# Retuned engine schedule: query max-subtraction for the first sequence moved from GpSimd to VectorE, first key product split, last y-statistics chunk split, tail reordered

A Trainium2 kernel in raw Bass, reviewed for correctness before it was run.

## The reference

~~~python
import numpy as np
import jax
import jax.numpy as jnp
def _softmax(x, axis=-1):
    return jax.nn.softmax(x, axis=axis)
def _gelu(x):
    return jax.nn.gelu(x, approximate=True)
def _silu(x):
    return jax.nn.silu(x)
def _sigmoid(x):
    return jax.nn.sigmoid(x)
def _layernorm(x, axis=-1, eps=1e-05):
    m = jnp.mean(x, axis=axis, keepdims=True)
    v = jnp.var(x, axis=axis, keepdims=True)
    return (x - m) / jnp.sqrt(v + eps)
def _scatter_add(tgt, idx, src, axis=0):
    return tgt.at[idx].add(src)
def _segment_sum(src, seg, n):
    return jax.ops.segment_sum(src, seg, n)
kernel_name = 'mk_cond_seq_d1_seqx_r2_9059db'
def setup_inputs(seed: int=0):
    np.random.seed(seed)
    _w = jnp.asarray
    def _rec_inputs():
        import jax
        import jax.numpy as jnp
        _rk = jax.random.key(seed)
        x = 7.22e-05 + 1 * jax.random.normal(jax.random.fold_in(_rk, 1), (2, 2048, 512), jnp.float32)
        _lenS = 2048 - jax.random.randint(jax.random.fold_in(_rk, 7), (2,), 0, max(1, 2048 // 4) + 1, jnp.int32)
        _lenS2 = 2048 - jax.random.randint(jax.random.fold_in(_rk, 8), (2,), 0, max(1, 2048 // 4) + 1, jnp.int32)
        cond_2048 = 0.00782532 + 1.00527 * jax.random.normal(jax.random.fold_in(_rk, 11), (2, 1024), jnp.float32)
        _validS = jnp.arange(2048)[None, :] < _lenS[:, None]
        _validS2 = jnp.arange(2048)[None, :] < _lenS2[:, None]
        _causal = jnp.tril(jnp.ones((2048, 2048), dtype=bool))
        mask_BxSx1_fk1 = jnp.where(jnp.ones((2, 2048, 1), dtype=bool), 1.0, 0.0).astype(jnp.float32)
        return (x, cond_2048, mask_BxSx1_fk1)
    x, cond_2048, mask_BxSx1_fk1 = _rec_inputs()
    def _L0_cond_setup():
        import jax, jax.numpy as jnp
        import numpy as np
        B, T, D, H, TE = (4, 1024, 512, 8, 1024)
        EPS = 1e-05
        def _ln(x, w, b):
            m = jnp.mean(x, axis=-1, keepdims=True)
            v = jnp.mean((x - m) ** 2, axis=-1, keepdims=True)
            return (x - m) * jax.lax.rsqrt(v + EPS) * w + b
        key = jax.random.key(seed)
        ks = jax.random.split(key, 16)
        s = 0.02
        inp = {'x': jax.random.normal(ks[0], (B, T, D), jnp.float32), 'emb': jax.random.normal(ks[1], (B, TE), jnp.float32), 'src_mask': (jax.random.uniform(ks[2], (B, T, 1)) > 0.2).astype(jnp.float32), 'num_head': H, 'ln_w': jnp.ones((D,), jnp.float32), 'ln_b': jnp.zeros((D,), jnp.float32), 'Wq': jax.random.normal(ks[3], (D, D), jnp.float32) * s, 'bq': jnp.zeros((D,), jnp.float32), 'Wk': jax.random.normal(ks[4], (D, D), jnp.float32) * s, 'bk': jnp.zeros((D,), jnp.float32), 'Wv': jax.random.normal(ks[5], (D, D), jnp.float32) * s, 'bv': jnp.zeros((D,), jnp.float32), 'W_emb': jax.random.normal(ks[6], (TE, 2 * D), jnp.float32) * s, 'b_emb': jnp.zeros((2 * D,), jnp.float32), 'ln2_w': jnp.ones((D,), jnp.float32), 'ln2_b': jnp.zeros((D,), jnp.float32), 'W_out': jax.random.normal(ks[7], (D, D), jnp.float32) * s, 'b_out': jnp.zeros((D,), jnp.float32)}
        return inp
    _L0_cond_all = _L0_cond_setup()
    _L0_cond_in = {k: v for k, v in _L0_cond_all.items() if k in ('ln_w', 'ln_b', 'Wq', 'bq', 'Wk', 'bk', 'Wv', 'bv', 'W_emb', 'b_emb', 'ln2_w', 'ln2_b', 'W_out', 'b_out')}
    del _L0_cond_all
    return {'x': x, 'cond_2048': cond_2048, 'mask_BxSx1_fk1': mask_BxSx1_fk1, 'L0_cond_ln_w': _L0_cond_in['ln_w'], 'L0_cond_ln_b': _L0_cond_in['ln_b'], 'L0_cond_Wq': _L0_cond_in['Wq'], 'L0_cond_bq': _L0_cond_in['bq'], 'L0_cond_Wk': _L0_cond_in['Wk'], 'L0_cond_bk': _L0_cond_in['bk'], 'L0_cond_Wv': _L0_cond_in['Wv'], 'L0_cond_bv': _L0_cond_in['bv'], 'L0_cond_W_emb': _L0_cond_in['W_emb'], 'L0_cond_b_emb': _L0_cond_in['b_emb'], 'L0_cond_ln2_w': _L0_cond_in['ln2_w'], 'L0_cond_ln2_b': _L0_cond_in['ln2_b'], 'L0_cond_W_out': _L0_cond_in['W_out'], 'L0_cond_b_out': _L0_cond_in['b_out']}
def reference(x, cond_2048, mask_BxSx1_fk1, L0_cond_ln_w, L0_cond_ln_b, L0_cond_Wq, L0_cond_bq, L0_cond_Wk, L0_cond_bk, L0_cond_Wv, L0_cond_bv, L0_cond_W_emb, L0_cond_b_emb, L0_cond_ln2_w, L0_cond_ln2_b, L0_cond_W_out, L0_cond_b_out):
    import jax
    import jax.numpy as jnp
    def _L0_cond_ref(x, emb, src_mask, num_head, ln_w, ln_b, Wq, bq, Wk, bk, Wv, bv, W_emb, b_emb, ln2_w, ln2_b, W_out, b_out):
        import jax, jax.numpy as jnp
        import numpy as np
        B, T, D, H, TE = (4, 1024, 512, 8, 1024)
        EPS = 1e-05
        def _ln(x, w, b):
            m = jnp.mean(x, axis=-1, keepdims=True)
            v = jnp.mean((x - m) ** 2, axis=-1, keepdims=True)
            return (x - m) * jax.lax.rsqrt(v + EPS) * w + b
        b, t, d = x.shape
        h = num_head
        dh = d // h
        xn = _ln(x, ln_w, ln_b)
        q = xn @ Wq + bq
        k = xn @ Wk + bk + (1.0 - src_mask) * -1000000.0
        q = jax.nn.softmax(q.reshape(b, t, h, dh), axis=-1)
        k = jax.nn.softmax(k.reshape(b, t, h, dh), axis=1)
        v = ((xn @ Wv + bv) * src_mask).reshape(b, t, h, dh)
        att = jnp.einsum('bnhd,bnhl->bhdl', k, v)
        y = jnp.einsum('bnhd,bhdl->bnhl', q, att).reshape(b, t, d)
        emb_out = (jax.nn.silu(emb) @ W_emb + b_emb)[:, None, :]
        scale, shift = jnp.split(emb_out, 2, axis=2)
        hh = _ln(y, ln2_w, ln2_b) * (1.0 + scale) + shift
        hh = jax.nn.silu(hh) @ W_out + b_out
        return x + hh
    x = _L0_cond_ref(x, cond_2048, mask_BxSx1_fk1, 8, L0_cond_ln_w, L0_cond_ln_b, L0_cond_Wq, L0_cond_bq, L0_cond_Wk, L0_cond_bk, L0_cond_Wv, L0_cond_bv, L0_cond_W_emb, L0_cond_b_emb, L0_cond_ln2_w, L0_cond_ln2_b, L0_cond_W_out, L0_cond_b_out)
    return x
_drawn_inputs = setup_inputs
def setup_inputs(seed=0):
    import zlib
    import numpy as np
    out = dict(_drawn_inputs(seed))
    spreads = {'L0_cond_ln_w': (1.0, 0.6),
     'L0_cond_ln_b': (0.0, 0.1),
     'L0_cond_bq': (0.0, 0.8),
     'L0_cond_bk': (0.0, 0.8),
     'L0_cond_bv': (0.0, 0.1),
     'L0_cond_b_emb': (0.0, 0.1),
     'L0_cond_ln2_w': (1.0, 0.2),
     'L0_cond_ln2_b': (0.0, 0.311),
     'L0_cond_b_out': (0.0, 0.1)}
    factors = {'L0_cond_Wq': 8.0, 'L0_cond_Wk': 8.0}
    for name, (base, spread) in spreads.items():
        noise = np.random.default_rng([zlib.crc32(name.encode()), seed]).standard_normal(out[name].shape)
        drawn = base * np.exp(spread * noise) if base else spread * noise
        out[name] = jnp.asarray(drawn.astype(out[name].dtype))
    for name, factor in factors.items():
        out[name] = (out[name] * factor).astype(out[name].dtype)
    return out
~~~

## The kernel before

This version passed the check below.

Parts that the change does not touch are left out, as marked.

~~~python
from contextlib import ExitStack
import concourse.bass as bass
from concourse import mybir
F32 = mybir.dt.float32
F32R = mybir.dt.float32r
U32 = mybir.dt.uint32
I32 = mybir.dt.int32
ALU = mybir.AluOpType
ACT = mybir.ActivationFunctionType
AX_X = mybir.AxisListType.X
P = 128
EPS = 1e-5
MASK_PENALTY = 1e6
RSQRT_SEED = 0x5F3759DF
def cond_linear_attention(nc, x, cond, mask, ln_w, ln_b, wq, bq, wk, bk, wv, bv, w_emb, b_emb,
                          ln2_w, ln2_b, w_out, b_out, out):
    B, S, D = x.shape
    TE = cond.shape[1]
    DH = 64
    NB = D // P
    NT = 4
    T = S // P
    NTE = TE // P
    H = D // DH
    YW = P + 2
    YS = 2 * P
    XR = 8
    YR = 6
    SR = T
    RR = 3
    HI, LO = 3, 2
    assert NB == 4 and H == 8 and B == 2 and NTE == 8 and T == 16
    x_tok = x.rearrange("b (n p) d -> p (b n) d", p=P)
    out_tok = out.rearrange("b (n p) d -> p (b n) d", p=P)
    LNW, LNB, LN2W, LN2B, BEMB = 0, NB, 2 * NB, 3 * NB, 4 * NB
    COND = BEMB + 2 * NB
    MASK = COND + B * NTE
    ROWS = MASK + B * T
    FIRST = LN2W
    XC = [[(0, 2), (2, 6), (6, 10), (10, 14), (14, 16)]] * 2
    YC = [[(0, 4), (4, 8), (8, 12), (12, 14), (14, 16)], [(0, 2), (2, 4), (4, 6), (6, 9), (9, 12), (12, 16)]]
    HT = 12
    YF = 8
    LATE = 2
    def nth_chunk(chunks, b, n):
        return sum(len(chunks[k]) for k in range(b)) + next(i for i, (_, e) in enumerate(chunks[b]) if n < e) + 1
    with ExitStack() as ctx:
        def sb(name, shape, dt=F32):
            return ctx.enter_context(nc.sbuf_tensor(name, shape, dt))
        def sem(name):
            return ctx.enter_context(nc.semaphore(name))
        ps = ctx.enter_context(nc.psum_tensor("ps", [P, 8, 512], F32))
        KB, QB, TB, OB, ZB, YB, YTB = 0, 1, 2, 3, 4, 5, 7
        wk_hi, wk_lo = sb("wk_hi", [P, NB, D], F32R), sb("wk_lo", [P, NB, D], F32R)
        wq_hi, wq_lo = sb("wq_hi", [P, NB, D], F32R), sb("wq_lo", [P, NB, D], F32R)
        wo_hi, wo_lo = sb("wo_hi", [P, NB, D], F32R), sb("wo_lo", [P, NB, D], F32R)
        wv_mod = sb("wv_mod", [P, NB, D])
        bk_all, bq_all, bo_all = (sb(n, [P, D]) for n in ("bk_all", "bq_all", "bo_all"))
        ident = sb("ident", [P, P])
        part = sb("part", [P, P])
        ones = sb("ones", [P, 32])
        pick = sb("pick", [P, B])
# ... lines 63 to 68 left out
        x_in = sb("x_in", [P, XR, D])
        zT_hi, zT_lo = sb("zT_hi", [P, 2, NB, P], F32R), sb("zT_lo", [P, 2, NB, P], F32R)
        kf = sb("kf", [P, T, D])
        eq = sb("eq", [P, T, D])
        qs = sb("qs", [P, D])
        qmax = sb("qmax", [P, H])
        km = sb("km", [P, D])
        kcol = sb("kcol", [P, NB])
# ... lines 77 to 84 left out
        def stat_tiles(n):
            return {"raw": sb(n + "_raw", [P, NT, 6]), "mv": sb(n + "_mv", [P, NT, 2]),
                    "v": sb(n + "_v", [P, NT]), "bits": sb(n + "_bits", [P, NT], U32),
                    "y": sb(n + "_y", [P, NT], I32), "a": sb(n + "_a", [P, NT]),
                    "b": sb(n + "_b", [P, NT])}
        xst, yst = stat_tiles("xst"), [stat_tiles("yst0"), stat_tiles("yst1")]
        def in_psum(st, at):
            mv = ps[:, QB, at:at + 2 * NT].rearrange("p (t k) -> p t k", k=2)
            v, bits, a, b = (ps[:, QB, at + 2 * NT + NT * k:at + 3 * NT + NT * k] for k in range(4))
            return {"raw": st["raw"], "mv": mv, "v": v, "bits": bits.bitcast(U32), "y": st["y"], "a": a, "b": b}
        yst_ps = [in_psum(yst[k], 64 * k) for k in range(2)]
# ... lines 96 to 102 left out
        def h_hi(m):
            if m < HT:
                return (zm_hi, ek_hi)[m % 2][:, HI - 1, :]
            return zT_hi[:, m % 4].rearrange("p f c -> p (f c)") if m % 4 < 2 else wk_hi[:, m % 4 - 2, :]
        def h_lo(m):
            if m < HT:
                return (zm_lo, ek_lo)[m % 2][:, LO - 1, :]
            return zT_lo[:, m % 4].rearrange("p f c -> p (f c)") if m % 4 < 2 else wk_lo[:, m % 4 - 2, :]
        def y_of(m):
            return y[:, m % YR, :] if m < T else kf[:, m - T, :]
        def y_bank(m):
            return QB if T <= m < T + YF and m % 2 else YB
        def yt_bank(m):
            return ps[:, KB if m >= T and m % 2 == 0 else YTB, :]
# ... lines 117 to 164 left out
        def _(sp):
# ... lines 166 to 177 left out
            def spread(v, to, done):
                sp.dma_start(to, v.rearrange("(o d) -> o d", o=1).broadcast_to([P, D])).then_inc(s[done], 16)
            load_x(0, 0, 0)
            for v, at in ((ln2_w, LN2W), (ln2_b, LN2B), (b_emb, BEMB)):
# ... lines 182 to 232 left out
        def _(act):
# ... lines 234 to 242 left out
            act.dma_start(wq_raw, wq.rearrange("(c p) n -> p c n", p=P)).then_inc(s["wq_in"], 16)
            def normalise_x(b, n):
                at, _, _ = x_use(b, 0, n)
                act.wait_ge(s["x_norm"], nth_chunk(XC, b, n))
# ... lines 247 to 254 left out
            def exp_q(b, n):
                act.wait_ge(s["q_shift"], T * b + n + 1)
                if b:
                    act.wait_ge(s["eqT_ps"], n + 1)
                act.activation(eq[:, n, :], qs[:], ACT.Exp).then_inc(s["q_exp"], 1)
            def exp_k(b, n):
                act.wait_ge(s["k_shift"], T * b + n + 1)
# ... lines 262 to 271 left out
            def zm_high(b, n):
# ... lines 273 to 279 left out
                else:
                    act.wait_ge(s["zm_ok"], nth_masked(b, n, False))
                place_free(b, n)
                copy(zm_hi[:, n % HI, :], x_in[:, at, :], "zm_hi_ok")
# ... lines 284 to 304 left out
            def normalise_y(m):
                act.wait_ge(s["y_norm"], nth_chunk(YC, m // T, m % T))
                act.activation(y_of(m), y_of(m), ACT.Identity, bias=y_shift[:, m % SR:m % SR + 1],
                               scale=y_r[:, m % SR:m % SR + 1]).then_inc(s["yn_ok"], 1)
# ... lines 309 to 333 left out
            def wk_high(f):
                copy(wk_hi[:, f, :], wk_raw[:, f, :], "wk_hi_ok", ln_weight(f))
            def wq_high(f):
                copy(wq_hi[:, f, :], wq_raw[:, f, :], "wq_hi_ok", ln_weight(f))
            act.wait_ge(s["wk_in0"], 16)
            wk_high(0)
            wk_high(1)
            normalise_x(0, 0)
            normalise_x(0, 1)
            act.wait_ge(s["wk_in1"], 16)
            wk_high(2)
# ... lines 345 to 351 left out
            copy(bias_part, ps[:, YTB, :], "bq_copy")
            normalise_x(0, 2)
            normalise_x(0, 3)
            for n in range(T):
                if 2 <= n + 1 < T:
                    zT_high(0, n + 1)
                if 4 <= n + 2 < T:
                    normalise_x(0, n + 2)
                if n:
                    if n - 1 < T - 2:
# ... lines 362 to 381 left out
            copy(emb_rows[1], ps[:, YTB, :], "emb_ok")
            def next_tokens(n):
                if n == 1:
                    exp_q(0, T - 1)
            state_steps(0, next_tokens)
            sums_out(0)
            normalise_x(1, 0)
            normalise_x(1, 1)
            zT_high(1, 0)
            turned_q(0)
            for t in range(T):
                if t + 1 < T:
                    zT_high(1, t + 1)
                if t + 1 < T:
                    turned_q(t + 1)
                if t >= NT:
                    normalise_y(t - NT)
                if t >= 5:
                    h_high(t - 5)
                if t:
                    exp_q(1, t - 1)
                if t >= 2:
                    turned_q_in_place(t - 2)
                if t == T - 1:
                    normalise_y(HT)
                if t + 2 < T:
                    normalise_x(1, t + 2)
                if t >= NT:
                    scale_shift(t - NT)
            h_high(HT - 1)
            zm_high(1, 0)
            normalise_y(HT + 1)
            exp_k(1, 0)
            ek_high(1, 0)
            scale_shift(HT)
            zm_high(1, 1)
            exp_k(1, 1)
            ek_high(1, 1)
            exp_q(1, T - 1)
            h_high(HT)
            scale_shift(HT + 1)
            def last_outputs(n):
                if n == 2:
                    h_high(HT + 1)
                if n == 7:
                    normalise_y(HT + 2)
                    normalise_y(HT + 3)
# ... lines 429 to 451 left out
        def _(pool):
            pool.memset(ident[:], 0.0).then_inc(s["ident0"], 1)
            pool.wait_ge(s["ident0"], 1)
            pool.affine_select(out=ident[:], in_=ident[:], compare_op=ALU.not_equal, fill=1.0, base=0,
                               pattern=[[-1, P]], channel_multiplier=1).then_inc(s["ident_ok"], 1)
            def q_shift(b, n):
                pool.wait_ge(s["q_max"], T * b + n + 1)
                q_heads = qs[:].rearrange("p (h d) -> p h d", h=H)
                pool.tensor_tensor(q_heads, q_heads, qmax[:].unsqueeze(2).broadcast_to([P, H, DH]),
                                   ALU.subtract).then_inc(s["q_shift"], 1)
            def h_low(m):
                pool.wait_ge(s["h_hi_ok"], m + 1)
                if 2 <= m < HT:
                    pool.wait_ge(s["o_ps"], m - 1)
                elif m >= T:
                    pool.wait_ge(s["o_ps"], m - 3)
                pool.tensor_tensor(h_lo(m), th_of(m), h_hi(m).bitcast(F32), ALU.subtract).then_inc(s["h_lo_ok"], 1)
            def add_bias(m):
                pool.wait_ge(res_in[m % RR], 16 * (m // RR + 1))
                pool.tensor_tensor(res[:, m % RR, :], res[:, m % RR, :], bo_all[:], ALU.add).then_inc(s["res_b"], 1)
            steps_done = [0]
            def y_root(m):
                c = nth_chunk(YC, 1, m % T) - 1
                first, end = (YC[0] + YC[1])[c]
                if m % T != end - 1:
                    return
                st, of, tiles = yst[c % 2], slice(0, end - first), slice(first, end)
                def step(ins):
                    steps_done[0] += 1
                    ins.then_inc(s["y_step"], 1)
                    pool.wait_ge(s["y_step"], steps_done[0])
                pool.wait_ge(s["y_mom"], c - len(YC[0]) + 1)
                root, r = st["y"][:, of].bitcast(F32), y_r[:, tiles]
                for k in range(3):
                    step(pool.tensor_tensor(st["b"][:, of], st["v"][:, of], root, ALU.mult))
                    step(pool.tensor_tensor(st["a"][:, of], st["b"][:, of], root, ALU.mult))
                    step(pool.tensor_scalar(st["b"][:, of], st["a"][:, of], -0.5, 1.5, ALU.mult, ALU.add))
                    step(pool.tensor_tensor(r, st["b"][:, of], root, ALU.mult))
                    root = r
                step(pool.tensor_tensor(st["a"][:, of], st["mv"][:, of, 0], r, ALU.mult))
                pool.tensor_scalar(y_shift[:, tiles], st["a"][:, of], -1.0, None, ALU.mult).then_inc(s["y_norm"], 1)
            for n in range(T):
                q_shift(0, n)
                if 2 <= n < 2 + NB:
                    f = n - 2
                    pool.wait_ge(s["wo_hi_ok"], f + 1)
                    pool.tensor_tensor(wo_lo[:, f, :], wo_raw[:, f, :], wo_hi[:, f, :].bitcast(F32),
                                       ALU.subtract).then_inc(s["wo_lo_ok"], 1)
            pool.wait_ge(s["bias_in"], 32)
            for t in range(T):
                if t >= 5:
                    h_low(t - 5)
                    add_bias(t - 5)
                if t == T - 1:
                    h_low(HT - 1)
                q_shift(1, t)
            add_bias(HT - 1)
            for m in range(HT, T - 1):
                h_low(m)
            pool.wait_ge(s["g_ps"], 2 * T)
            for m in range(HT, T - 1):
                add_bias(m)
            y_root(T + 1)
            h_low(T - 1)
# ... lines 516 to 523 left out
        def _(dve):
            def carry():
                dve.memset(go[:], 0.0)
            steps_of = {"xstat": 0, "ystat": 0}
# ... lines 528 to 530 left out
            def finish_part(k, st, tiles, r, shift, step, done):
# ... lines 532 to 538 left out
                if k == 0:
                    carry()
                    for t in range(tiles):
                        link(dve.bn_aggr(st["mv"][:, t, :], st["raw"][:, t, :]))
# ... lines 543 to 559 left out
            def xst_of(b, c):
                return yst[0] if b and c == 0 else xst
            def x_tile_stats(b, n):
                at, landed, value = x_use(b, 0, n)
# ... lines 564 to 580 left out
            def x_part(b, n):
                c, t = n // NT + 2, n % NT
                first, end = XC[b][min(c, len(XC[b]) - 1)]
                if c < len(XC[b]):
                    if t < (end - first) // 2:
                        x_tile_stats(b, first + 2 * t)
                        x_tile_stats(b, first + 2 * t + 1)
                    elif t == 3 and b:
                        x_masked(b, c)
            def x_part_end(b, n):
                if n // NT + 2 < len(XC[b]):
                    x_finish(b, n // NT + 2, ((), (0,), (1, 2), (3,))[n % NT])
            def zT_low(b, n):
                dve.wait_ge(s["zT_hi_ok"], T * b + n + 1)
                dve.tensor_tensor(flat(zT_lo[:, n % 2]), z_bank(T * b + n), flat(zT_hi[:, n % 2]).bitcast(F32),
                                  ALU.subtract).then_inc(s["zT_lo_ok"], 1)
            def k_tile(b, n):
                m = T * b + n
                dve.wait_ge(s["k_ps"], m + 1)
                dve.scalar_tensor_tensor(out=kf[:, n, :], in0=ps[:, OB if m == 1 else KB, :], scalar=pen[:, m:m + 1],
                                         in1=bk_all[:], op0=ALU.add, op1=ALU.add).then_inc(s["k_sum"], 1)
                if n:
                    dve.wait_ge(s["k_sum"], m + 1)
                    if n > 1:
                        dve.wait_ge(s["k_max"], (T - 1) * b + n - 1)
                    dve.tensor_tensor(km[:], kf[:, 0, :] if n == 1 else km[:], kf[:, n, :],
                                      ALU.max).then_inc(s["k_max"], 1)
            def q_add(b, n):
                m = T * b + n
                dve.wait_ge(s["q_ps"], m + 1)
                if m:
                    dve.wait_ge(s["q_exp"], m)
                dve.tensor_tensor(qs[:], ps[:, TB if m == 1 else QB, :], bq_all[:], ALU.add).then_inc(s["q_sum"], 1)
            def q_top(b, n):
                m = T * b + n
                dve.wait_ge(s["q_sum"], m + 1)
                dve.tensor_reduce(qmax[:], qs[:].rearrange("p (h d) -> p h d", h=H), AX_X,
                                  ALU.max).then_inc(s["q_max"], 1)
            def keys_top(b):
                dve.wait_ge(s["kmT_ps"], b + 1)
                dve.tensor_reduce(kcol[:], ps[:, YB, :].rearrange("p (j c) -> p j c", j=NB), AX_X,
                                  ALU.max).then_inc(s["kcol_ok"], 1)
            def masked_z(b, n):
                at, landed, value = x_use(b, 1, n)
                dve.wait_ge(landed, value)
                dve.wait_ge(s["xm_ok"], 2 * nth_chunk(XC, b, n))
                dve.tensor_scalar(x_in[:, at, :], x_in[:, at, :], xm_r[:, n:n + 1], xm_shift[:, n:n + 1],
                                  ALU.mult, ALU.add).then_inc(s["zm_ok"], 1)
            def place_free(b, n):
                if n >= LO:
                    dve.wait_ge(s["g_ps"], T * b + n - LO + 1)
                elif b and n == LO - 1:
                    dve.wait_ge(s["o_ps"], HT)
            def zm_low(b, n):
                at, _, _ = x_use(b, 1, n)
                dve.wait_ge(s["zm_hi_ok"], T * b + n + 1)
                place_free(b, n)
                dve.tensor_tensor(zm_lo[:, n % LO, :], x_in[:, at, :], zm_hi[:, n % HI, :].bitcast(F32),
                                  ALU.subtract).then_inc(s["zm_lo_ok"], 1)
            def k_less_max(b, n):
                dve.wait_ge(s["kmax_ps"], b + 1)
                dve.tensor_tensor(kf[:, n, :], kf[:, n, :], ps[:, YB + 1, :], ALU.subtract).then_inc(s["k_shift"], 1)
            def ek_low(b, n):
                dve.wait_ge(s["ek_hi_ok"], T * b + n + 1)
                place_free(b, n)
                dve.tensor_tensor(ek_lo[:, n % LO, :], kf[:, n, :], ek_hi[:, n % HI, :].bitcast(F32),
                                  ALU.subtract).then_inc(s["ek_lo_ok"], 1)
            def state_steps(b, beside=lambda n: None):
                for n in range(T):
# ... lines 650 to 678 left out
            def att_blocks(b):
# ... lines 680 to 683 left out
                for h in range(2):
                    r = slice(DH * h, DH * h + DH)
                    dve.tensor_tensor(att[r, :, DH * h:DH * h + DH],
                                      ps[r, YB + 1, :].rearrange("p (q h d) -> p q h d", q=NB, h=2)[:, :, h, :],
                                      rz[r, :].unsqueeze(2).broadcast_to([DH, NB, DH]), ALU.mult).then_inc(s["att_step"], 1)
            def y_tile(m):
                tile = ps[:, y_bank(m):y_bank(m) + 2, :].rearrange("p k (q c) -> p (k q) c", c=YS)
                rec_m = rec[:, m % 2, :].rearrange("p (q h) -> p q h", h=2)
# ... lines 692 to 698 left out
                dve.tensor_tensor(y_of(m).rearrange("p (q h d) -> p q h d", q=NB, h=2),
                                  tile[:, :, 0:P].rearrange("p q (h d) -> p q h d", h=2),
                                  rec_m.unsqueeze(3).broadcast_to([P, NB, 2, DH]), ALU.mult).then_inc(s["y_ok"], 1)
            def y_raw(m):
                c = nth_chunk(YC, m // T, m % T) - 1
                first, _ = (YC[0] + YC[1])[c]
# ... lines 705 to 715 left out
            def y_moments(m):
                c = nth_chunk(YC, 1, m % T) - 1
                first, end = (YC[0] + YC[1])[c]
                if m % T == end - 1:
                    st = yst[c % 2]
                    dve.wait_ge(s["ystat"], steps_of["ystat"])
                    if c >= len(YC[0]) + 2:
                        dve.wait_ge(s["y_norm"], c - 1)
                    carry()
                    for t in range(end - first):
                        steps_of["ystat"] += 1
# ... lines 727 to 738 left out
            def normalise_late(m):
                dve.wait_ge(s["y_norm"], nth_chunk(YC, m // T, m % T))
                dve.tensor_scalar(y_of(m), y_of(m), y_r[:, m % SR:m % SR + 1], y_shift[:, m % SR:m % SR + 1],
                                  ALU.mult, ALU.add).then_inc(s["yn_late"], 1)
            def silu(m):
                dve.wait_ge(s["th_ok"], m + 1)
                dve.scalar_tensor_tensor(out=th_of(m), in0=th_of(m), scalar=1.0, in1=u_of(m),
                                         op0=ALU.add, op1=ALU.mult).then_inc(s["h_ok"], 1)
            def out_tile(m):
                dve.wait_ge(s["o_ps"], m + 1)
                dve.wait_ge(s["res_b"], m + 1)
# ... lines 750 to 753 left out
            dve.wait_ge(s["att0"], 1)
            dve.memset(att[0:DH, :, P:P + 1], 1.0).then_inc(s["att0"], 1)
            dve.memset(att[DH:P, :, P + 1:P + 2], 1.0).then_inc(s["att0"], 1)
            dve.memset(ones[:], 1.0).then_inc(s["ones_ok"], 1)
            dve.wait_ge(s["ident_ok"], 1)
            dve.tensor_reduce(pick[:], ident[:].rearrange("p (g c) -> p c g", c=32)[:, 0:B, :], AX_X,
                              ALU.add).then_inc(s["pick_ok"], 1)
            x_tile_stats(0, 0)
# ... lines 762 to 766 left out
            def weight_low(lo, raw, hi, step, f):
                dve.wait_ge(s[step + "_hi_ok"], f + 1)
                dve.scalar_tensor_tensor(out=lo[:, f, :], in0=raw[:, f, :], scalar=cols[:, LNW + f:LNW + f + 1],
                                         in1=hi[:, f, :].bitcast(F32), op0=ALU.mult,
                                         op1=ALU.subtract).then_inc(s[step + "_lo_ok"], 1)
            weight_low(wk_lo, wk_raw, wk_hi, "wk", 0)
            weight_low(wk_lo, wk_raw, wk_hi, "wk", 1)
            zT_low(0, 0)
            weight_low(wk_lo, wk_raw, wk_hi, "wk", 2)
            weight_low(wk_lo, wk_raw, wk_hi, "wk", 3)
            zT_low(0, 1)
            for f in range(NB):
                weight_low(wq_lo, wq_raw, wq_hi, "wq", f)
                x_tile_stats(0, 2 + f)
            dve.wait_ge(s["vec_ps"], 2)
            dve.tensor_copy(cols[:, FIRST:ROWS], ps[:, YB + 1, 0:ROWS - FIRST]).then_inc(s["cols_ok"], 1)
            x_finish(0, 1)
            dve.wait_ge(s["cols_ok"], 2)
            dve.tensor_scalar(pen[:], cols[:, MASK:ROWS], 1.0, MASK_PENALTY, ALU.subtract, ALU.mult).then_inc(s["pen_ok"], 1)
            dve.wait_ge(s["bk_in"], 16)
            dve.wait_ge(s["kb_ps"], 1)
            dve.tensor_tensor(bk_all[:], bk_all[:], ps[:, YB, :], ALU.add).then_inc(s["bk_ok"], 1)
            dve.wait_ge(s["bk_ok"], 1)
            dve.wait_ge(s["pen_ok"], 1)
            k_tile(0, 0)
            zT_low(0, 2)
            dve.wait_ge(s["bq_in"], 16)
            dve.wait_ge(s["bq_ps"], 1)
            dve.tensor_tensor(bq_all[:], bq_all[:], ps[:, YB + 1, :], ALU.add).then_inc(s["bq_ok"], 1)
            dve.wait_ge(s["bq_ok"], 1)
            q_add(0, 0)
            q_top(0, 0)
            k_tile(0, 1)
            dve.tensor_tensor(lnb_w[:], cols[:, LNB:LNB + NB], cols[:, LNW:LNW + NB], ALU.subtract).then_inc(s["lnbw_ok"], 1)
            x_part(0, 0)
            q_add(0, 1)
            zT_low(0, 3)
            q_top(0, 1)
            k_tile(0, 2)
            q_add(0, 2)
            q_top(0, 2)
            x_part(0, 1)
            x_part_end(0, 1)
            x_part_end(0, 2)
            for n in range(3, T):
                if n + 1 < T:
                    zT_low(0, n + 1)
                x_part(0, n)
                x_part_end(0, n)
                if 10 <= n < 10 + len(XC[0]):
                    x_masked(0, n - 10)
                if n == T - 2:
                    dve.wait_ge(s["wv_ok"], NB)
                k_tile(0, n)
                if n < T - 2:
                    q_add(0, n)
# ... lines 823 to 863 left out
            x_finish(1, 1)
            zT_low(1, 0)
            x_masked(1, 0)
            x_masked(1, 1)
            att_blocks(0)
            for t in range(T):
                if t >= 6:
                    out_tile(t - 6)
                if t + 1 < T:
                    zT_low(1, t + 1)
                if t >= 5:
                    silu(t - 5)
                if t % NT < 3:
                    x_part(1, t)
                k_tile(1, t)
                if t < T - 1:
                    q_add(1, t)
                    q_top(1, t)
                y_tile(t)
                if t < T - 1:
                    y_raw(t)
                    y_finish(t)
                x_part_end(1, t)
                if t % NT == 3:
                    x_part(1, t)
                if t == 1:
                    condition_scale()
            keys_top(1)
            y_raw(T - 1)
            silu(HT - 1)
            masked_z(1, 0)
            k_less_max(1, 0)
            out_tile(HT - 2)
            k_less_max(1, 1)
            zm_low(1, 0)
# ... lines 899 to 904 left out
            silu(HT)
            out_tile(HT - 1)
            zm_low(1, 1)
            ek_low(1, 1)
# ... lines 909 to 913 left out
                if n == 10:
                    silu(HT + 2)
            state_steps(1, last_outputs)
            att_blocks(1)
            y_tile(T)
            y_tile(T + 1)
            y_raw(T)
            y_raw(T + 1)
            y_moments(T + 1)
            silu(HT + 3)
            y_tile(T + 2)
            y_raw(T + 2)
            out_tile(HT)
            y_tile(T + 3)
            y_raw(T + 3)
            y_moments(T + 3)
            out_tile(HT + 1)
            out_tile(HT + 2)
            y_tile(T + 4)
            silu(T)
            y_tile(T + 5)
            silu(T + 1)
            y_raw(T + 4)
            y_raw(T + 5)
            y_moments(T + 5)
            y_tile(T + 6)
            y_raw(T + 6)
            y_tile(T + 7)
            y_raw(T + 7)
            for m in range(T, 2 * T):
                out_tile(m - 1)
                if m + 2 < 2 * T:
                    silu(m + 2)
                for k, parts in ((m + 6, (2, 3)), (m + 7, (0, 1))):
                    if T + 6 < k < 2 * T:
                        y_finish(k, parts)
                if m + 8 < 2 * T:
                    y_tile(m + 8)
                    y_raw(m + 8)
                if 2 * T - LATE <= m + 5 < 2 * T:
                    normalise_late(m + 5)
            out_tile(2 * T - 1)
        @block.tensor
        def _(pe):
            def split_product(o, a, bb, start, stop):
                pe.matmul(o, a[0], bb[0], start=start, stop=False)
                pe.matmul(o, a[0], bb[1], start=False, stop=False)
                return pe.matmul(o, a[1], bb[0], start=False, stop=stop)
            def turn(o, i):
                return pe.transpose(o, i, ident[0:i.shape[0], 0:i.shape[0]])
            def turn_z(b, n):
                m = T * b + n
                at, _, _ = x_use(b, 0, n)
                pe.wait_ge(s["z_ok"], m + 1)
                if m > 1:
                    pe.wait_ge(s["zT_lo_ok"], m)
                for f in range(NB):
                    last = turn(blk(z_bank(m), f), blk(x_in[:, at, :], f))
                last.then_inc(s["zT_ps"], 1)
            def product_k(b, n):
                m = T * b + n
                pe.wait_ge(s["zT_lo_ok"], m + 1)
                if m >= 2:
                    pe.wait_ge(s["k_sum"], m if m > 2 else 1)
                if b and n == 0:
                    pe.wait_ge(s["gT_a"], 1)
                for f in range(NB):
                    if m == 0:
                        pe.wait_ge(s["wk_lo_ok"], f + 1)
                    last = split_product(ps[:, OB if m == 1 else KB, :], (zT_hi[:, n % 2, f, :], zT_lo[:, n % 2, f, :]),
                                         (wk_hi[:, f, :], wk_lo[:, f, :]), f == 0, f == NB - 1)
                last.then_inc(s["k_ps"], 1)
            def product_q(b, n):
                m = T * b + n
                if m >= 2:
                    pe.wait_ge(s["q_sum"], m if m > 2 else 1)
                if b and n == 0:
                    pe.wait_ge(s["gT_d"], 1)
                for f in range(NB):
                    if m == 0:
                        pe.wait_ge(s["wq_lo_ok"], f + 1)
                    last = split_product(ps[:, TB if m == 1 else QB, :], (zT_hi[:, n % 2, f, :], zT_lo[:, n % 2, f, :]),
                                         (wq_hi[:, f, :], wq_lo[:, f, :]), f == 0, f == NB - 1)
                last.then_inc(s["q_ps"], 1)
            def key_bias(f):
                last = pe.matmul(ps[:, YB, :], cols[:, LNB + f:LNB + f + 1].broadcast_to([P, P]), wk_raw[:, f, :],
                                 start=(f == 0), stop=(f == NB - 1))
                if f == NB - 1:
                    last.then_inc(s["kb_ps"], 1)
            def bias_parts(by, raw, done):
                for f in range(NB):
                    last = pe.matmul(ps[32 * f:32 * f + 32, YTB, :], by[:, f:f + 1].broadcast_to([P, 32]), raw[:, f, :],
                                     start=True, stop=True)
                last.then_inc(s[done], 1)
# ... lines 1008 to 1016 left out
            def condition_columns():
# ... lines 1018 to 1020 left out
                last.then_inc(s["embT_ps"], 1)
            def turn_kmax(b):
                pe.wait_ge(s["k_max"], (T - 1) * (b + 1))
                if b:
# ... lines 1025 to 1028 left out
            def spread_kmax(b):
                pe.wait_ge(s["kcol_ok"], b + 1)
                for j in range(NB):
                    last = turn(blk(ps[:, YB + 1, :], j), kcol[:, j:j + 1].broadcast_to([P, P]))
                last.then_inc(s["kmax_ps"], 1)
            def sum_exponentials():
# ... lines 1035 to 1038 left out
            def product_g(b, n):
# ... lines 1040 to 1042 left out
                for j in (0, 2, 1, 3) if n == 0 else range(NB):
                    if n == 0 and j == 1:
                        pe.wait_ge(s["q_sum"], T * b + T)
                    if n == 0 and j == 2 and b:
                        pe.wait_ge(s["eqT1_ok"], T - 2)
                    if n == 0 and j == 3 and b:
                        pe.wait_ge(s["o_ok"], HT)
                    last = split_product(ps[:, j, :], (blk(zm_hi[:, n % HI, :], j), blk(zm_lo[:, n % LO, :], j)),
                                         (ek_hi[:, n % HI, :], ek_lo[:, n % LO, :]), n == 0, n == T - 1)
                    if n == T - 1 and j < NB - 1:
                        last.then_inc(s["g_done"], 1)
                last.then_inc(s["g_ps"], 1)
# ... lines 1055 to 1088 left out
            def product_y(m):
# ... lines 1090 to 1104 left out
                last.then_inc(s["y_ps"], 1)
            def turn_y(m):
                if m < 2 * T - LATE:
                    pe.wait_ge(s["yn_ok"], m + 1)
# ... lines 1109 to 1176 left out
            condition(1)
            turn_kmax(0)
            product_q(0, T - 2)
            spread_kmax(0)
# ... lines 1181 to 1184 left out
            sum_exponentials()
            pe.wait_ge(s["pick_ok"], 1)
            condition_columns()
            products_att(0)
            turn_q(0)
            turn_z(1, 0)
            for t in range(T):
                if t + 1 < T:
                    turn_z(1, t + 1)
                product_k(1, t)
                if t + 1 < T:
                    turn_q(t + 1)
                if t < T - 1:
                    product_q(1, t)
                if t >= 2:
                    turn_q_in_place(t - 2)
                if t == 0:
                    pe.wait_ge(s["att0"], 3)
                product_y(t)
                if t >= 4:
                    turn_y(t - 4)
                if t == T - 1:
                    turn_kmax(1)
                if t >= 5:
                    product_out(t - 5)
            spread_kmax(1)
            product_q(1, T - 1)
            turn_y(HT)
            product_out(HT - 1)
            turn_y(HT + 1)
            for n in range(T):
                product_g(1, n)
                if n in (9, 12):
                    turn_y(HT + n // 3 - 1)
            sum_exponentials()
            products_att(1)
            turn_q_in_place(T - 2)
            turn_q_in_place(T - 1)
            product_y(T)
            product_y(T + 1)
            product_out(HT)
            product_y(T + 2)
            product_y(T + 3)
            product_out(HT + 1)
            product_out(HT + 2)
            turn_y(T)
            turn_y(T + 1)
            product_y(T + 4)
            product_y(T + 5)
            turn_y(T + 2)
            product_out(HT + 3)
            product_y(T + 6)
            product_y(T + 7)
            for m in range(T, 2 * T):
                product_out(m)
                if m + 3 < 2 * T:
                    turn_y(m + 3)
                if m + YF < 2 * T:
                    product_y(m + YF)
_INS = ["x", "cond_2048", "mask_BxSx1_fk1"] + ["L0_cond_" + n for n in (
    "ln_w", "ln_b", "Wq", "bq", "Wk", "bk", "Wv", "bv", "W_emb", "b_emb", "ln2_w", "ln2_b", "W_out", "b_out")]
def kernel(**inputs):
    import numpy as _np
    import concourse.bacc as _bacc
    from concourse import mybir as _mybir
    from concourse.bass_utils import run_bass_kernel_spmd as _run
    nc = _bacc.Bacc("TRN2", target_bir_lowering=False, num_devices=1)
    arrays, args = {}, []
    for name in _INS:
        a = _np.ascontiguousarray(inputs[name])
        arrays[f"in_{name}_dram"] = a
        args.append(nc.dram_tensor(f"in_{name}_dram", a.shape, _mybir.dt.from_np(a.dtype), kind="ExternalInput").ap())
    shape = _np.shape(inputs["x"])
    args.append(nc.dram_tensor("out_dram", shape, _mybir.dt.float32, kind="ExternalOutput").ap())
    cond_linear_attention(nc, *args)
# ... lines 1260 to 1262 left out
~~~

## The change

The change shortens stalls at the start, at the turn between the two sequences and in the tail. For the first sequence VectorE now subtracts the per-head query maximum right after computing it, which saves a round trip to GpSimd. The first key product starts on the high part of z before the low part exists. The last y-statistics chunk is split in two, and several transposes, evacuations and normalisations move earlier or later so that TensorE, ScalarE and VectorE wait less on each other.

~~~diff
--- before.py
+++ after.py
@@ -37,9 +37,9 @@
     MASK = COND + B * NTE
     ROWS = MASK + B * T
     FIRST = LN2W
     XC = [[(0, 2), (2, 6), (6, 10), (10, 14), (14, 16)]] * 2
-    YC = [[(0, 4), (4, 8), (8, 12), (12, 14), (14, 16)], [(0, 2), (2, 4), (4, 6), (6, 9), (9, 12), (12, 16)]]
+    YC = [[(0, 4), (4, 8), (8, 12), (12, 14), (14, 16)], [(0, 2), (2, 4), (4, 6), (6, 9), (9, 12), (12, 14), (14, 16)]]
     HT = 12
     YF = 8
     LATE = 2
     def nth_chunk(chunks, b, n):
@@ -399,13 +399,15 @@
                 if t >= 5:
                     h_high(t - 5)
                 if t:
                     exp_q(1, t - 1)
+                if t < NT:
+                    normalise_x(1, t + 2)
                 if t >= 2:
                     turned_q_in_place(t - 2)
                 if t == T - 1:
                     normalise_y(HT)
-                if t + 2 < T:
+                if NT <= t < T - 2:
                     normalise_x(1, t + 2)
                 if t >= NT:
                     scale_shift(t - NT)
             h_high(HT - 1)
@@ -490,9 +492,8 @@
                     root = r
                 step(pool.tensor_tensor(st["a"][:, of], st["mv"][:, of, 0], r, ALU.mult))
                 pool.tensor_scalar(y_shift[:, tiles], st["a"][:, of], -1.0, None, ALU.mult).then_inc(s["y_norm"], 1)
             for n in range(T):
-                q_shift(0, n)
                 if 2 <= n < 2 + NB:
                     f = n - 2
                     pool.wait_ge(s["wo_hi_ok"], f + 1)
                     pool.tensor_tensor(wo_lo[:, f, :], wo_raw[:, f, :], wo_hi[:, f, :].bitcast(F32),
@@ -613,10 +614,15 @@
                 dve.tensor_tensor(qs[:], ps[:, TB if m == 1 else QB, :], bq_all[:], ALU.add).then_inc(s["q_sum"], 1)
             def q_top(b, n):
                 m = T * b + n
                 dve.wait_ge(s["q_sum"], m + 1)
-                dve.tensor_reduce(qmax[:], qs[:].rearrange("p (h d) -> p h d", h=H), AX_X,
-                                  ALU.max).then_inc(s["q_max"], 1)
+                q_heads = qs[:].rearrange("p (h d) -> p h d", h=H)
+                dve.tensor_reduce(qmax[:], q_heads, AX_X, ALU.max).then_inc(s["q_max"], 1)
+                if b == 0:
+                    dve.wait_ge(s["q_max"], m + 1)
+                    carry()
+                    dve.tensor_tensor(q_heads, q_heads, qmax[:].unsqueeze(2).broadcast_to([P, H, DH]),
+                                      ALU.subtract).then_inc(s["q_shift"], 1)
             def keys_top(b):
                 dve.wait_ge(s["kmT_ps"], b + 1)
                 dve.tensor_reduce(kcol[:], ps[:, YB, :].rearrange("p (j c) -> p j c", j=NB), AX_X,
                                   ALU.max).then_inc(s["kcol_ok"], 1)
@@ -788,16 +794,16 @@
             dve.tensor_tensor(bk_all[:], bk_all[:], ps[:, YB, :], ALU.add).then_inc(s["bk_ok"], 1)
             dve.wait_ge(s["bk_ok"], 1)
             dve.wait_ge(s["pen_ok"], 1)
             k_tile(0, 0)
-            zT_low(0, 2)
+            k_tile(0, 1)
             dve.wait_ge(s["bq_in"], 16)
             dve.wait_ge(s["bq_ps"], 1)
             dve.tensor_tensor(bq_all[:], bq_all[:], ps[:, YB + 1, :], ALU.add).then_inc(s["bq_ok"], 1)
             dve.wait_ge(s["bq_ok"], 1)
+            zT_low(0, 2)
             q_add(0, 0)
             q_top(0, 0)
-            k_tile(0, 1)
             dve.tensor_tensor(lnb_w[:], cols[:, LNB:LNB + NB], cols[:, LNW:LNW + NB], ALU.subtract).then_inc(s["lnbw_ok"], 1)
             x_part(0, 0)
             q_add(0, 1)
             zT_low(0, 3)
@@ -931,18 +937,20 @@
             out_tile(HT + 2)
             y_tile(T + 4)
             silu(T)
             y_tile(T + 5)
+            y_raw(T + 4)
             silu(T + 1)
-            y_raw(T + 4)
             y_raw(T + 5)
             y_moments(T + 5)
             y_tile(T + 6)
+            y_tile(T + 7)
+            out_tile(HT + 3)
             y_raw(T + 6)
-            y_tile(T + 7)
             y_raw(T + 7)
             for m in range(T, 2 * T):
-                out_tile(m - 1)
+                if m > T:
+                    out_tile(m - 1)
                 if m + 2 < 2 * T:
                     silu(m + 2)
                 for k, parts in ((m + 6, (2, 3)), (m + 7, (0, 1))):
                     if T + 6 < k < 2 * T:
@@ -971,16 +979,23 @@
                     last = turn(blk(z_bank(m), f), blk(x_in[:, at, :], f))
                 last.then_inc(s["zT_ps"], 1)
             def product_k(b, n):
                 m = T * b + n
+                if m == 0:
+                    pe.wait_ge(s["zT_hi_ok"], 1)
+                    for f in range(NB):
+                        pe.wait_ge(s["wk_lo_ok"], f + 1)
+                        for w in (wk_hi, wk_lo):
+                            pe.matmul(ps[:, KB, :], zT_hi[:, 0, f, :], w[:, f, :], start=(f == 0 and w is wk_hi), stop=False)
+                    pe.wait_ge(s["zT_lo_ok"], 1)
+                    for f in range(NB):
+                        last = pe.matmul(ps[:, KB, :], zT_lo[:, 0, f, :], wk_hi[:, f, :], start=False, stop=(f == NB - 1))
                 pe.wait_ge(s["zT_lo_ok"], m + 1)
                 if m >= 2:
                     pe.wait_ge(s["k_sum"], m if m > 2 else 1)
                 if b and n == 0:
                     pe.wait_ge(s["gT_a"], 1)
-                for f in range(NB):
-                    if m == 0:
-                        pe.wait_ge(s["wk_lo_ok"], f + 1)
+                for f in range(NB if m else 0):
                     last = split_product(ps[:, OB if m == 1 else KB, :], (zT_hi[:, n % 2, f, :], zT_lo[:, n % 2, f, :]),
                                          (wk_hi[:, f, :], wk_lo[:, f, :]), f == 0, f == NB - 1)
                 last.then_inc(s["k_ps"], 1)
             def product_q(b, n):
@@ -1202,15 +1217,14 @@
                     pe.wait_ge(s["att0"], 3)
                 product_y(t)
                 if t >= 4:
                     turn_y(t - 4)
-                if t == T - 1:
-                    turn_kmax(1)
                 if t >= 5:
                     product_out(t - 5)
+            turn_kmax(1)
+            turn_y(HT)
             spread_kmax(1)
             product_q(1, T - 1)
-            turn_y(HT)
             product_out(HT - 1)
             turn_y(HT + 1)
             for n in range(T):
                 product_g(1, n)
@@ -1230,12 +1244,12 @@
             turn_y(T)
             turn_y(T + 1)
             product_y(T + 4)
             product_y(T + 5)
-            turn_y(T + 2)
             product_out(HT + 3)
             product_y(T + 6)
             product_y(T + 7)
+            turn_y(T + 2)
             for m in range(T, 2 * T):
                 product_out(m)
                 if m + 3 < 2 * T:
                     turn_y(m + 3)
~~~

## The check

The check is the build for the chip, then a run in the instruction-level simulator with its race detector on. The run must end, and the outputs must be finite and agree with the reference within bounds. The ways it can end:

A. it passes
B. a data race: two accesses to the same memory (SBUF, PSUM or DRAM) that nothing orders, a PSUM bank conflict among them
C. a semaphore race: a wait that different increments can meet, or an increment or clear that is not ordered with a wait and can change what the wait sees
D. deadlock or hang: instructions wait on each other for ever, whether the build finds the cycle, the simulator stops, or the run times out
E. NaN or inf turns up in an output or on the way
F. wrong values: finite, but they differ from the reference by more than the check allows
G. a read of memory that was never written or still holds another tile's data, or an access out of bounds
H. the build refuses the kernel: no space, an operand or instruction that the hardware rules do not allow, or a check of the builder such as low-precision accumulation
I. the chip stops the program with an error

## The review, before the run

**y chunks.** `YC[1]` now has seven chunks, so c runs to 11 and `y_norm` to 12.
- Tiles 12–13 wait for 11 and tiles 14–15 for 12.
- `y_finish` ends c=10 in trips T+6 and T+7, and c=11 in trips T+8 and T+9.
- `y_raw(T+14)` first writes `yst[1]` in trip T+6, after c=9 ended in trip T+5.
- `normalise_late(T+14)` runs in trip T+9 after its parts (2, 3). Safe.

**normalise_x.** t<4 takes the early branch and 4..13 the late one, so each tile runs once. Tiles 2–5 belong to chunk (2, 6), finished by `x_finish(1, 1)` before the loop. Safe.

**First key product.** There are still 12 matmuls, with a single `start` and a single `stop`. The waits on `zT_hi_ok`, `wk_lo_ok` 1..4 and `zT_lo_ok` are all met by earlier work, and `last` is defined for m=0. This needs `z_bank(0)` not to be KB. That definition is not shown, but ZB is the natural reading.

**k_tile(0, 1) moved up.** It needs `product_k(0, 1)`, which writes OB and needs only `zT_lo_ok` ≥ 2. `turn_z(0, 2)` also needs only 2. A cycle would require `turn_z(0, 3)` to come before that product, which is unlikely.

**Turn between sequences.** `turn_y(HT)` now precedes `spread_kmax(1)`. It needs `normalise_y(HT)` and, for its bank, presumably `scale_shift(11)`. Both are in ScalarE's trip 15 and neither needs the spread. `turn_kmax(1)` after `product_out(10)` needs only trip-15 work. No cycle found.

**Tail.** `out_tile(HT + 3)` runs once, because the loop is guarded by `if m > T`. `y_tile(T + 7)` needs `product_y(T + 7)`, which precedes the moved `turn_y(T + 2)`. `silu(T + 2)` comes later. Safe.

**q_shift counts.** VectorE makes increments 1..16 and GpSimd makes 17..32. GpSimd's first follows `q_max` ≥ 17. That follows `q_add(1, 0)`, which waits `q_exp` ≥ 16, and so follows `q_shift` = 16. The two sources are ordered. On VectorE, `qs` and `qmax` are ordered by the `q_sum` and `q_max` waits, and the next `q_add` waits for `q_exp`.

**Least trusted: what the removed `q_shift(0, n)` also ordered.** GpSimd's program still reads `wo_raw[:, f, :]` for `wo_lo`. Before, those reads sat at n=2..5 between GpSimd's q_shift increments. So `act.wait_ge(s["q_shift"], ...)` in `exp_q`, and then VectorE's `q_exp` waits, ordered every later writer after them. Now those increments come from VectorE, and in the shown code no ScalarE or VectorE wait in the first sequence reaches these GpSimd reads.

This matters if `wo_raw` shares memory, and the budget says it must.
- The visible tiles take about 154 KiB per partition: weights 48, `wv_mod` 8, biases 6, `x_in` 16, zT 8, `kf` 32, `eq` 32, `qs` and `km` 4.
- The zm/ek slots (20), `y` (12) and `res` (6) bring it to about 192.
- Three raw weights (`wk_raw`, `wq_raw`, `wo_raw`) add 24, past the roughly 208 KiB usable that the Trainium skill gives in "SBUF — State Buffer".

`if n == T - 2: dve.wait_ge(s["wv_ok"], NB)` just before `k_tile` suggests that something read by the steps that raise `wv_ok` lies in `kf[:, 14]`. It also suggests that waits were placed only where no chain existed. `wo_raw` is then probably `kf[:, 8:12]` or a piece of `eq`.

At `k_tile(0, 8)` VectorE has waited `q_exp` ≥ 7. That used to imply GpSimd's `q_shift(0, 6)`, after all four reads. It now implies only VectorE's own subtraction. Neither `k_tile` nor `exp_q` waits on `wo_lo_ok`, and the diff adds no such wait. The overwrite is then unordered with the GpSimd read, even if the timing is benign. Only a hidden `wo_lo_ok` wait, such as one before a DMA that reuses the space, would save it.

**Numerics.** The subtraction is the same and the accumulation order differs only slightly. Both are harmless.

Chances: A 0.35, B 0.52, C 0.02, D 0.05, E 0.01, F 0.02, G 0.01, H 0.01, I 0.01.

Forecast: B

## The result

The version failed with a data race.

~~~text
RaceCondition: Single-core race (core 0)
WRITE(eq) without proper synchronization with prior op READ(eq) which is Pool instruction #8, but this WRITE is only synchronized with Pool instructions through #7.
Prior Instruction I-1371 :  PL TensorTensor wait:S[wo_hi_ok]>=1 out=[dt.float32r@wo_lo_set:[[2048, 128], [1, 512]]] in=[dt.float32@eq_set+3072:[[8192, 128], [1, 512]], dt.float32@wo_hi_set:[[2048, 128], [1, 512]]] op=AluOpType.subtract  update:S[wo_lo_ok]++1
Current Instruction I-358 : ACT Activation wait:S[q_shift]>=7 out=[dt.float32@eq_set+3072:[[8192, 128], [1, 512]]] in=[dt.float32@qs_set:[[512, 128], [1, 512]], 0, 1, 0] func=ActivationFunctionType.Exp  update:S[q_exp]++1
~~~

## The repair

A later version passed the same check. Against the failing version:

~~~diff
--- before.py
+++ after.py
@@ -250,18 +250,20 @@
                 m = T * b + n
                 act.wait_ge(s["zT_ps"], m + 1)
                 if m >= 2:
                     act.wait_ge(s["q_ps"], m - 1)
                 copy(flat(zT_hi[:, n % 2]), z_bank(m), "zT_hi_ok")
             def exp_q(b, n):
                 act.wait_ge(s["q_shift"], T * b + n + 1)
                 if b:
                     act.wait_ge(s["eqT_ps"], n + 1)
+                elif 6 <= n < 6 + NB:
+                    act.wait_ge(s["wo_lo_ok"], n - 5)
                 act.activation(eq[:, n, :], qs[:], ACT.Exp).then_inc(s["q_exp"], 1)
             def exp_k(b, n):
                 act.wait_ge(s["k_shift"], T * b + n + 1)
                 act.activation(kf[:, n, :], kf[:, n, :], ACT.Exp).then_inc(s["k_exp"], 1)
             def place_free(b, n):
                 if n >= HI:
                     act.wait_ge(s["g_ps"], T * b + n - HI + 1)
                 elif b and n == HI - 1:
                     act.wait_ge(s["o_ps"], HT)
@@ -613,19 +615,18 @@
                     dve.wait_ge(s["q_exp"], m)
                 dve.tensor_tensor(qs[:], ps[:, TB if m == 1 else QB, :], bq_all[:], ALU.add).then_inc(s["q_sum"], 1)
             def q_top(b, n):
                 m = T * b + n
                 dve.wait_ge(s["q_sum"], m + 1)
                 q_heads = qs[:].rearrange("p (h d) -> p h d", h=H)
                 dve.tensor_reduce(qmax[:], q_heads, AX_X, ALU.max).then_inc(s["q_max"], 1)
                 if b == 0:
                     dve.wait_ge(s["q_max"], m + 1)
-                    carry()
                     dve.tensor_tensor(q_heads, q_heads, qmax[:].unsqueeze(2).broadcast_to([P, H, DH]),
                                       ALU.subtract).then_inc(s["q_shift"], 1)
             def keys_top(b):
                 dve.wait_ge(s["kmT_ps"], b + 1)
                 dve.tensor_reduce(kcol[:], ps[:, YB, :].rearrange("p (j c) -> p j c", j=NB), AX_X,
                                   ALU.max).then_inc(s["kcol_ok"], 1)
             def masked_z(b, n):
                 at, landed, value = x_use(b, 1, n)
                 dve.wait_ge(landed, value)
~~~

## Which parts matter

Each of these was run through the same check:

- only the part of the repair at lines 259 to 259 (from `act.activation(eq[:, n, :], qs[:], ACT.Exp).then_inc(s["q_exp"], 1)`) of the failing version: failed with a data race ("RaceCondition: Single-core race (core 0) / WRITE(go) without proper synchronization with prior op WRITE(go) which is DVE instruction #171, but this WRITE is only synchronized with DVE instructions through #170. / Prior Instruction I-1990 : DVE Memset wait:S[q_max]>=9 out=[dt.float32@go_set:[[1, 128], [1, 1]]] mode=Const constant=0 ")
- only the part of the repair at lines 622 to 622 (from `carry()`) of the failing version: failed with a data race, as before

## Why

The version carries two independent data races. The first one printed concerns `eq`.

**The race on `eq`.** The diff removed `q_shift(0, n)` from GpSimd's first loop and left the `wo_lo` subtraction there, which reads `wo_raw[:, f, :]`. The message shows where that input lies. For `wo_hi_ok` >= 1, so f = 0, it is `eq_set+3072`. Since 3072 = 6 × 512, this is `eq[:, 6, :]`. The repair waits at 6 <= n < 6 + NB, which agrees with the four raw pieces lying in `eq[:, 6]` to `eq[:, 9]`.

The unordered writer is ScalarE's `act.activation(eq[:, n, :], qs[:], ACT.Exp)`. Its `q_shift` >= 7 is `T * b + n + 1` with b = 0 and n = 6.

Before the change, increment 7 was GpSimd's `q_shift(0, 6)`. It stood after the four subtractions of trips n = 2 to 5, so the one wait also ordered the exponential after those reads. Now VectorE's subtraction in `q_top` makes increments 1 to 16 and says nothing about GpSimd's progress. The exponential is known to follow GpSimd only through #7, and the read is #8. The Pool instruction just before that read in the code is the `affine_select`, and VectorE waits for its `ident_ok` before it makes any `q_shift` increment, which would give #7.

**The race on `go`.** `q_top` also gained `carry()`, which is `dve.memset(go[:], 0.0)`. With only the new `exp_q` wait, the check stops on two writes of `go`. The earlier one is a memset waiting for `q_max` >= 9, so it is the `carry()` of `q_top(0, 8)`.

The later instruction is not printed. From `q_top(0, n)` to `q_top(0, n + 1)` the chain subtraction, `exp_q`, `q_exp` wait in `q_add` gives an order. The first other `carry()` after `q_top(0, 8)` in the printed part is in trip n = 9. There `x_part_end(0, 9)` calls `x_finish(0, 4, (0,))`, presumably reaching `finish_part` with k = 0 before `q_add(0, 9)` waits for `q_exp`.

In trip 9 `x_part` issues no statistics, because chunk (14, 16) has (16 - 14) // 2 = 1 pair and t = 1. A wait on statistics would therefore not reach past that memset. In trip 5 statistics do follow `q_top(0, 4)`, which would explain why no earlier pair is reported. This is inference, since the waits of `x_finish` are left out.

**The repair.** `act.wait_ge(s["wo_lo_ok"], n - 5)` asks for 1, 2, 3, 4 at n = 6, 7, 8, 9. GpSimd adds one per f in order, so each overwrite follows the read of its own piece. That is a cure: the order now exists on its own semaphore.

Deleting `carry()` from `q_top` removes the extra writes. The subtraction uses only `qs` and `qmax`, and the `q_max` wait already orders it after the reduction. That too removes the conflict rather than hiding it.

The runs of parts show that both are needed. The wait alone ends in the `go` race. Deleting `carry()` alone still gives a data race "as before". The repair leaves the chunk split, the split first key product and the reordered tail as they are, and the repaired version passes, so none of them fails this check.

The evidence does not settle why `carry()` was added, what else uses `go`, or whether a wait before the next `carry()` would serve as well (not run).

## On a chip

The `eq` race could do harm: the Trainium skill ("Trainium Architecture — The Big Picture") says that engines run independently and unsynchronised access to one memory is a real hazard, and a late GpSimd read would build `wo_lo` from exponentials, giving finite wrong outputs. Nothing shown says whether GpSimd would ever be that late. By the code, every `carry()` writes 0.0 to `go`, so if the later write, which is not printed, is a `carry()` too, the order of those two writes would not change its value.

## The review in hindsight

The forecast was right, and the deciding step was asking what the removed call had also ordered: "what the removed `q_shift(0, n)` also ordered". The memory budget then gave a reason for `wo_raw` to share space, and the review saw that "Neither `k_tile` nor `exp_q` waits on `wo_lo_ok`".

Its worked example was `k_tile(0, 8)` writing `kf`. The tool names ScalarE's exponential for n = 6 writing `eq`, which the review offered only as "a piece of `eq`". The placement lies in lines left out.

It missed the second race. The step "On VectorE, `qs` and `qmax` are ordered by the `q_sum` and `q_max` waits" passed over the `carry()` that follows them. The diff shows that new call. The printed body `dve.memset(go[:], 0.0)` and the call in `finish_part` show one buffer written from several places with no semaphore increment on the write. Listing `go` among the buffers touched by `q_top`, and comparing `q_top(0, 8)` with `x_part_end(0, 9)`, would have raised the question before any run.

## What to carry to other kernels

When an operation moves to another engine, list everything its old semaphore increment proved about the old engine's earlier work, not only the data it passed on. Reads that stayed behind need a wait of their own wherever their buffer is reused, unless another chain still orders them. When a helper that writes a shared scratch tile gains a call site, check that write against every other call, on the same engine too: the checker here rejected two unordered writes of one such tile, the earlier a VectorE memset and the later, by inference, one too. Fixing the first race reported may only uncover the next one.
